# A change to a kernel

A Trainium2 kernel in raw Bass. Each change is traced through the code before it is run; then its result is given, and at the end why.

## The inputs

From the reference program:

~~~python
kernel_name = 'mk_vit_tower_cls_d1_tok_img1024_r4_82cc04'
~~~

The reference program's inputs, by name, type and shape:

~~~text
x: float32 [8, 1, 512, 256]
cls_tok: float32 [1, 1, 256]
L0_tok_w_qkv: float32 [768, 256]
L0_tok_b_qkv: float32 [768]
L0_tok_w_out: float32 [256, 256]
L0_tok_b_out: float32 [256]
L0_attn_a_params: float32 [128]
L0_attn_B_w: float32 [256, 256]
L0_attn_C_w: float32 [256, 256]
L0_attn_D: float32 [256]
L0_ffn_Wg_s: float32 [512, 256]
L0_ffn_Wu_s: float32 [512, 256]
L0_ffn_Wd_s: float32 [256, 512]
L0_ffn_Wg: float32 [8, 512, 256]
L0_ffn_Wu: float32 [8, 512, 256]
L0_ffn_Wd: float32 [8, 256, 512]
L0_ffn_Wr: float32 [8, 256]
L0_ffn_rb: float32 [8]
~~~

## The kernel

This version passes the check below. Parts that the changes do not touch are left out, as marked.

~~~python
from contextlib import ExitStack
import numpy as np
import concourse.bass as bass
from concourse import mybir
FP32 = mybir.dt.float32
BF16 = mybir.dt.bfloat16
I32 = mybir.dt.int32
U32 = mybir.dt.uint32
ALU = mybir.AluOpType
ACT = mybir.ActivationFunctionType
AX = mybir.AxisListType
P = 128
B, S, D = 8, 512, 256
DC = D // P
TT = S // P
H, HD = 16, 16
G = 4
NG = H // G
# ... lines 19 to 27 left out
E = 8
F = 512
FC = F // P
# ... lines 31 to 38 left out
def short(ap):
    return ap.bitcast(mybir.dt.float32r)
def split_products(pe, out, lhs, rhs, start, stop):
    for n, (a, b) in enumerate(((0, 0), (0, 1), (1, 0))):
        mm = pe.matmul(out, short(lhs[a]), short(rhs[b]), start=(start and n == 0), stop=(stop and n == 2))
    return mm
def places(nc, ctx):
    def sb(name, shape, dtype):
        return ctx.enter_context(nc.sbuf_tensor(name, shape, dtype))
    def pb(name, shape, dtype):
        return ctx.enter_context(nc.psum_tensor(name, shape, dtype))
    def sem(name):
        return ctx.enter_context(nc.semaphore(name))
# ... lines 52 to 54 left out
    def link(instruction, wait=True):
# ... lines 56 to 60 left out
def stage_qkv(nc, mem, dram):
    wqkv, bqk, bv = mem["wqkv"], mem["bqk"], mem["bv"]
    with ExitStack() as ctx:
        sb, pb, sem = places(nc, ctx)
        xt = mem["wu_e"][:, 0:2, :, :]
        qk_full, qk_rest = (mem["wu_e"][:, n:n + 2, :, :].rearrange("p e c n -> p (e c) n") for n in (2, 4))
        qk_parts = sb("qk_parts", [P, 4, PARTS, S], BF16)
        v_ones = sb("v_ones", [P, TT, H, VW], FP32)
# ... lines 69 to 75 stand in the diff
        before_f = sb("before_f", [P, P], FP32)
        lam = sb("lam", [P, 4], FP32)
        weights_in = sem("weights_in")
        x_in = [sem(f"x_in{n}") for n in range(2)]
# ... lines 80 to 94 left out
        block = ctx.enter_context(nc.Block())
        later_loads = mem["later_loads"] + [
            (a_col[:, :], dram["a_params"]), (sine[:, :], dram["sine"]), (b_w[:, :, :], dram["b_w"]),
            (c_T[:, :, :], dram["c_T"]), (to_planes[:, :, :], dram["to_planes"]),
            (from_planes[:, :, :], dram["from_planes"]), (before_f[:, :], dram["before"])]
        @block.gpsimd
        def _(pool):
            pool.memset(v_ones[:, :, :, :], 1.0).then_inc(ones_set, 1)
            with pool.Fori(0, B // 2) as i:
# ... lines 104 to 112 left out
        def _(sp):
# ... lines 114 to 139 left out
            for j in range(4):
                sp.wait_ge(parts_stored[j], 16 * B)
            sp.wait_ge(v_stored, 16 * B)
            sp.wait_ge(filled, 16 * 3)
        @block.tensor
        def _(pe):
# ... lines 146 to 175 left out
            pe.wait_ge(qk_out[0], B)
# ... lines 177 to 193 left out
        def _(dve):
# ... lines 195 to 199 left out
            dve.memset(mem["sin"][:, 0:1], 0.0).then_inc(lam_step, 1)
            dve.wait_ge(weights_in, 16 * len(mem["first_loads"]))
            dve.wait_ge(ones_set, 1)
            with dve.Fori(0, B // 2) as i:
                for par in range(2):
                    b = 2 * i + par
                    for j in range(4):
# ... lines 207 to 212 left out
                        dve.tensor_tensor(rest, full, parts[:, 0, :], ALU.subtract).then_inc(cut_step, 1)
# ... lines 214 to 216 left out
                        dve.tensor_tensor(parts[:, 2, :], rest, parts[:, 1, :], ALU.subtract).then_inc(cut[j], 1)
                    dve.wait_ge(v_stored, 16 * b)
                    for t in range(TT):
# ... lines 220 to 223 left out
                        dve.tensor_tensor(v_ones[:, t, :, 0:HD],
                                          v_ps[:, t // 2, t % 2, :].rearrange("p (h d) -> p h d", h=H),
                                          bv[:, :].rearrange("p (h d) -> p h d", h=H), ALU.add).then_inc(v_step, 1)
# ... lines 227 to 239 left out
def load_unit(sp, mem, dram, b, g, v_used=None):
    q_rows, k_rows, v_unit, done = mem["q_rows"], mem["k_rows"], mem["v_unit"], mem["unit_in"][g]
    for which, rows, order in ((0, q_rows, Q_PART), (1, k_rows, K_PART)):
# ... lines 243 to 251 left out
def raise_powers(pool, link, mem, scratch, k):
    cos, sin, power = mem["cos"], mem["sin"], mem["power"]
# ... lines 254 to 256 left out
    for to, part, by in ((0, cos, pc), (1, sin, ps), (2, cos, ps), (3, sin, pc)):
# ... lines 258 to 265 left out
def stage_attention(nc, mem, dram):
    ident, identb = mem["ident"], mem["identb"]
    with ExitStack() as ctx:
        sb, pb, sem = places(nc, ctx)
# ... lines 270 to 275 left out
        heads_T = sb("heads_T", [P, S], FP32)
# ... lines 277 to 297 left out
        LAST = B - 1
        KEY_JOBS = G * TT + 1
        def key_job(b, g, j):
            last = isinstance(b, int) and b == LAST and g == NG - 1
# ... lines 302 to 306 left out
        def key_bank_free(b, job):
            if job >= KEY_BANKS:
                return key_jobs_to(b, job - KEY_BANKS)
            last = max(n for n in range(NG * KEY_JOBS) if key_bank(n) == key_bank(job))
# ... lines 311 to 346 left out
        def _(pool):
            def split_max(b, g):
# ... lines 349 to 352 left out
                pool.sem_inc(split_step)
                pool.tensor_copy(max_parts[:, 0, :], rows).then_inc(max_split, 1)
                pool.wait_ge(max_split, 4 * u + 1)
                pool.tensor_tensor(neg_rest[:, :], rows, max_parts[:, 0, :], ALU.subtract).then_inc(max_split, 1)
                pool.wait_ge(max_split, 4 * u + 2)
                pool.sem_inc(split_step)
                pool.tensor_copy(max_parts[:, 1, :], neg_rest[:, :]).then_inc(max_split, 1)
                pool.wait_ge(max_split, 4 * u + 3)
                pool.tensor_tensor(max_parts[:, 2, :], neg_rest[:, :], max_parts[:, 1, :],
                                   ALU.subtract).then_inc(max_split, 1)
            def place_max(b, g):
                pool.wait_ge(key_read, max_turned(b, g))
                pool.sem_inc(split_step)
# ... lines 366 to 392 left out
        def _(sp):
# ... lines 394 to 406 left out
            sp.dma_start(mem["heads_in"][:, :, :].rearrange("p t n -> p (t n)"), dram["heads"][0, :, :]).then_inc(first_in, 16)
# ... lines 408 to 416 left out
        def _(pe):
# ... lines 418 to 460 left out
            def unit(b, g):
# ... lines 462 to 465 left out
                prev = not (isinstance(b, int) and b == 0 and g == 0)
# ... lines 467 to 502 left out
        def _(dve):
# ... lines 504 to 511 left out
            def normalise(b, g):
# ... lines 513 to 521 left out
                dve.tensor_tensor(heads[:, :, G * HD * g:G * HD * (g + 1)].rearrange("p t (h w) -> p t h w", h=G),
                                  cols[:, :, :, 0:HD],
                                  row_sum[:, :, :].unsqueeze(3).to_broadcast([P, TT, G, HD]),
                                  ALU.mult).then_inc(query_read, 1)
            def unit(b, g):
                b2, g2 = b + (g + 2) // NG, (g + 2) % NG
                ahead = not (isinstance(b2, int) and b2 > LAST)
                prev = not (isinstance(b, int) and b == 0 and g == 0)
# ... lines 530 to 546 left out
        def _(act):
            def copy_max(b, g):
# ... lines 549 to 556 left out
                act.activation(max_rows[:, :], turned_max(bank)[0:PARTS * G * TT, :], ACT.Copy).then_inc(key_read, 1)
# ... lines 558 to 562 left out
            def copy_pv(b, g):
                act.wait_ge(unit_used[g], b + 1)
                act.wait_ge(heads_turned, NG * b + g)
                act.activation(heads_T[:, :], pv[:, :], ACT.Copy).then_inc(pv_copied, 1)
# ... lines 567 to 583 left out
def top_two(dve, link, mem, probs, t):
    iota = mem["iota_e"][:, :].unsqueeze(1).to_broadcast([P, t, E])
    eq, key, least = mem["eq"][:, 0:t, :], mem["key"][:, 0:t, :], mem["least"][:, 0:t]
    for n in range(2):
# ... lines 588 to 594 left out
        if n == 0:
            link(dve.tensor_scalar(key, hot, -4.0, None, ALU.mult))
            link(dve.tensor_tensor(probs, probs, key, ALU.add))
TOP_STEPS = 14
def slot_rows(dve, link, mem, t, row_id):
    pos, picked, slot_f = mem["pos"][:, 0:t, :], mem["eq"][:, 0:t, :], mem["slot_f"]
    for n in range(2):
        link(dve.tensor_tensor(picked, mem["hot"][:, 0:t, n, :], pos, ALU.mult))
        link(dve.tensor_reduce(slot_f[:, 0:t, n], picked, AX.X, ALU.add))
# ... lines 604 to 607 left out
def shorten_weights(act, mem, n):
    w = (mem["wg_e"], mem["wu_e"])[n % 2]
    act.activation(short(mem["w_short"][:, n // 2, n % 2, :, :]), w[:, n // 2, :, :],
                   ACT.Copy).then_inc(mem["ev_cut"]["shortened"], 1)
def cut_weights(dve, mem, n):
    w, rest = ((mem["wg_e"], mem["wg_rest"]), (mem["wu_e"], mem["wu_rest"]))[n % 2]
    dve.wait_ge(mem["ev_cut"]["shortened"], n + 1)
    dve.tensor_tensor(short(rest[:, n // 2, :, :]), w[:, n // 2, :, :], mem["w_short"][:, n // 2, n % 2, :, :],
                      ALU.subtract).then_inc(mem["ev_cut"]["rest_made"], 1)
# ... lines 617 to 624 left out
    ).then_inc(mem["x_gathered"][r % FIRST_X], 16)
def stage_mix(nc, mem, dram):
    ident = mem["ident"]
# ... lines 628 to 643 stand in the diff
        probs = sb("mix_probs", [P, TT, E], FP32)
        for name, shape in (("counts", [P, E]), ("need", [P, E]), ("ends", [P, E]), ("tile_f", [P, 2, TILES])):
            mem[name] = sb(name, shape, FP32)
# ... lines 647 to 652 left out
        cls_u, cls_ud, cls_u2 = (h2[:, 1, n, :] for n in range(3))
        cls_u_T, cls_state, cls_u2_T = gate[:, 0:2, P:2 * P], gate[:, 2:4, P:2 * P], gate[:, 0:2, 2 * P:3 * P]
        cls_gate, cls_act_T = gate[:, :, 0:P], act_T[:, :, 0:P]
        turn = pb("mix_turn", [P, DC, S], FP32)
        made = pb("mix_made", [P, 2, S], FP32)
        pairs = pb("mix_pairs", [P, 2, 2, S], FP32)
        cls_ps = [pairs[:, n // 2, n % 2, :] for n in range(4)]
# ... lines 660 to 666 stand in the diff
        ev = {n: sem("mix_" + n) for n in names.split()}
        ev["acc_stored"] = mem["acc_stored"]
        block = ctx.enter_context(nc.Block())
        cos, sin = mem["cos"][:, 1:T1], mem["sin"][:, 1:T1]
        out_rows = dram["out"]
        def batches(eng, step):
            step(0, 0, False, True, True)
            with eng.Fori(0, (B - 2) // 2) as i:
                for par in range(2):
                    step(2 * i + par + 1, 1 - par, True, True, True)
            step(B - 1, 1, True, True, False)
            step(B, 0, True, False, False)
        @block.sync
        def _(sp):
# ... lines 681 to 684 left out
            def step(b, par, prev, this, nxt):
                if nxt:
                    sp.wait_ge(mem["heads_stored"], 16 * B)
                    sp.wait_ge(ev["heads_turned"], b + 1)
                    sp.dma_start(heads[:, :, :].rearrange("p t n -> p (t n)"),
                                 dram["heads"][bass.ds(b + 1, 1), :, :].rearrange("b p n -> p (b n)")
                                 ).then_inc(ev["heads_in"], 16)
                if not prev:
                    for name, rows, done in (("x_rows", cls_u2, "cls_h2"), ("out", cls_h, "cls_done")):
                        sp.wait_ge(ev[done], 2 if name == "x_rows" else 1)
                        sp.dma_start(dram[name][0:ROWS, :].rearrange("(b t) n -> b t n", t=T1)[:, 0, :],
                                     rows[0:B, :]).then_inc(ev["cls_stored"], 16)
                if this:
                    sp.wait_ge(ev["u2_done"], b + 1)
                    sp.dma_start(dram["x_rows"][bass.ds(T1 * b + 1, S), :].rearrange("(t p) n -> p t n", p=P),
                                 u2[:, :, :]).then_inc(ev["u2_stored"], 16)
                if nxt:
                    load_expert(b + 1)
                if not this:
                    sp.wait_ge(mem["tiles_listed"], 1)
                    sp.wait_ge(ev["slots_out"], 16 * (2 + 2 * TT * B))
                    for r in range(FIRST_X):
                        load_slot(sp, mem, dram, 0, r)
                if prev:
                    sp.wait_ge(ev["acc_done"], 2 * b)
                    sp.dma_start(out_rows[bass.ds(T1 * b - T1 + 1, S), :].rearrange("(t p) n -> p t n", p=P),
                                 h2[:, 1 - par, :, :]).then_inc(ev["acc_stored"], 16)
# ... lines 712 to 716 left out
        def _(pool):
            def inverse_deviation(b, which):
                pool.wait_ge(ev[f"stats{which}"], b + 1)
                pool.tensor_tensor(rstd[:, :], mv[:, :, 1], mem["minus_half"][:, 0:TT], ALU.pow).then_inc(ev[f"pow{which}"], 1)
# ... lines 721 to 733 stand in the diff
                    for n in range(2):
                        pool.indirect_dma_start(
                            out=dram["table"], in_=mem["pay"][:, 0, n, :], in_offset=None,
                            out_offset=bass.IndirectOffsetOnAxis(ap=mem["slot_i"][:, 0, n:n + 1].bitcast(U32), axis=0)
                        ).then_inc(ev["slots_out"], 16)
                if prev:
# ... lines 740 to 751 stand in the diff
                    pool.wait_ge(ev["cls_stored"], 32)
                    for r in range(FIRST_X):
                        pool.wait_ge(mem["slot_in"][r], 16)
                        pool.sem_inc(ev["scatter_begun"])
# ... lines 756 to 762 left out
            inverse_deviation(0, 1)
            batches(pool, step)
        @block.scalar
# ... lines 766 to 772 stand in the diff
                act.activation(to[:, :, :], turn[:, :, :], ACT.Copy).then_inc(ev[copied], 1)
# ... lines 774 to 781 stand in the diff
                    silu(b - 1, 1)
                if last:
                    act.wait_ge(mem["experts_in"], 16 * 3 * E)
# ... lines 785 to 794 stand in the diff
                if nxt:
                    copy_turned(heads_T, b + 1, "heads_turned", "hT_copied")
                if prev:
                    silu(b - 1, 3)
                if last:
# ... lines 800 to 821 stand in the diff
            class_copy(2, cls_u2_T, 3)
            act.wait_ge(mem["experts_in"], 16 * 3)
            for n in range(EARLY):
                shorten_weights(act, mem, n)
            act.wait_ge(ev["cls_biased"], 1)
            act.activation(cls_probs[:, :, :], cls_probs[:, :, :], ACT.Sigmoid).then_inc(ev["cls_sigmoid"], 1)
            act.wait_ge(ev["cls_up"], 1)
            act.activation(cls_gate, cls_ps[1].rearrange("p (m n) -> p m n", m=FC), ACT.Silu).then_inc(ev["cls_silu"], 1)
            batches(act, step)
        @block.tensor
        def _(pe):
            def turn_rows(rows, done):
                for c in range(DC):
                    for t in range(TT):
                        mm = pe.transpose(turn[:, c, t * P:(t + 1) * P], rows[:, t, c * P:(c + 1) * P], ident[:, :])
                mm.then_inc(ev[done], 1)
            def turn_heads(b):
                if not (isinstance(b, int) and b == 0):
                    pe.wait_ge(ev["heads_in"], 16 * b)
                turn_rows(heads, "heads_turned")
            def by_token(lhs, w, done):
                for t in range(TT):
                    for c in range(DC):
                        mm = pe.matmul(made[:, t // 2, (t % 2) * D:(t % 2 + 1) * D], lhs[:, c, t * P:(t + 1) * P],
                                       w[:, c, :], start=(c == 0), stop=(c == DC - 1))
                    if t % 2:
                        mm.then_inc(ev[done], 1)
            def project_out(b):
# ... lines 850 to 865 stand in the diff
                    for m in range(FC):
                        mm = pe.matmul(pairs[:, 0, half, (t % 2) * D:(t % 2 + 1) * D], act_T[:, m, t * P:(t + 1) * P],
                                       mem["wd_s"][:, m, :], start=(m == 0), stop=(m == FC - 1))
                mm.then_inc(ev["down_made"], 1)
            def count(j, nxt):
                pe.wait_ge(ev["chosen_done"], j + 1)
                if nxt:
                    pe.wait_ge(ev["hT_copied"], j + 3)
                pos = turn[:, 1, 0:(TT + 1) * E].rearrange("p (t e) -> p t e", e=E)
# ... lines 875 to 879 left out
            def step(b, par, prev, this, nxt):
                if this:
                    pe.wait_ge(ev["u_done"], b + 1)
                    pe.wait_ge(ev["logits_biased"], b)
                    turn_rows(u, "u_turned")
# ... lines 885 to 891 stand in the diff
                        for c in range(DC):
                            mm = pe.matmul(made[:, m, :], mem["m1_T"][:, c, m * P:(m + 1) * P], u_T[:, c, :],
# ... lines 894 to 899 stand in the diff
                if nxt:
                    turn_heads(b + 1)
                if prev:
                    shared_up(b - 1, 3)
                    if this:
                        count(b - 1, nxt)
                if this:
                    pe.wait_ge(ev["state_done"], b + 1)
                    by_token(hidden, mem["m2_T"], "y_made")
                if prev:
                    shared_down(b - 1, 0)
                    shared_down(b - 1, 1)
                if this:
                    pe.wait_ge(ev["u2_done"], b + 1)
                    pe.wait_ge(ev["counts_read"], b)
                    if nxt:
                        pe.wait_ge(ev["hT_copied"], b + 2)
                    turn_rows(u2, "u2_turned")
                if nxt:
# ... lines 919 to 924 stand in the diff
                                           mem["wr_T"][:, c, :], start=(c == 0), stop=(c == DC - 1))
                    mm.then_inc(ev["logits_made"], 1)
                    if not prev:
                        pe.wait_ge(ev["cls_done"], 1)
                    shared_up(b, 0)
# ... lines 930 to 937 left out
            def class_mix():
# ... lines 939 to 941 left out
                for m in range(2):
                    for c in range(2):
                        mm = pe.matmul(cls_ps[1][:, m * P:(m + 1) * P], mem["m1_T"][:, c, m * P:(m + 1) * P], cls_u_T[:, c, :],
# ... lines 945 to 947 left out
                class_product(2, cls_state, mem["m2_T"], D, "cls_y")
            def class_up():
# ... lines 950 to 952 left out
                class_product(0, cls_u2_T, mem["wr_T"], E, "cls_logits")
                for bank, w in ((1, mem["wg_s"]), (2, mem["wu_s"])):
                    for m in range(FC):
# ... lines 956 to 958 left out
                mm.then_inc(ev["cls_up"], 1)
            def class_down():
                pe.wait_ge(ev["cls_act"], 1)
                for m in range(FC):
                    mm = pe.matmul(cls_ps[3][:, 0:D], cls_act_T[:, m, :], mem["wd_s"][:, m, :], start=(m == 0), stop=(m == FC - 1))
# ... lines 964 to 967 left out
            class_up()
            batches(pe, step)
        @block.vector
# ... lines 971 to 977 stand in the diff
                rows = h2[:, par, 2 * half:2 * half + 2, :]
                dve.tensor_tensor(rows, pairs[:, 0, half, :].rearrange("p (t n) -> p t n", t=2), rows,
                                  ALU.add).then_inc(ev["acc_done"], 1)
            def sum_and_statistics(b, rows, term, which, link):
                product, done = (("out_made", "h_done"), ("y_made", "h2_done"))[which - 1]
                for n in range(2):
                    dve.wait_ge(ev[product], 2 * b + n + 1)
                    pair = rows[:, 2 * n:2 * n + 2, :]
                    dve.tensor_tensor(pair, made[:, n, :].rearrange("p (t n) -> p t n", t=2),
                                      pair if term is None else term, ALU.add).then_inc(ev[done], 1)
# ... lines 988 to 990 left out
                dve.sem_inc(ev["stats_ready"])
                for t in range(TT):
                    link(dve.bn_aggr(mv[:, t, :], stats[:, t, :]), wait=(t == TT - 1))
                dve.tensor_scalar(mv[:, :, 1], mv[:, :, 1], EPS, None, ALU.add).then_inc(ev[f"stats{which}"], 1)
            def normalise(b, rows, which):
                dve.wait_ge(ev[f"pow{which}"], b + 1)
                to = (u, u2)[which - 1]
                for t in range(TT):
                    last = dve.tensor_scalar(to[:, t, :], rows[:, t, :], mv[:, t, 0:1], rstd[:, t:t + 1],
                                             ALU.subtract, ALU.mult)
                last.then_inc(ev["u_done" if which == 1 else "u2_done"], 1)
            def place(j):
                link = chain(dve, ev["slot_steps"], (SLOT_STEPS + 2) * j)
                pos = turn[:, 1, 0:TT * E].rearrange("p (t e) -> p t e", e=E)
# ... lines 1005 to 1007 left out
                link(dve.tensor_tensor(mem["pos"][:, :, :], pos, mem["next_slot"][:, :].unsqueeze(1).to_broadcast([P, TT, E]),
                                       ALU.add))
                dve.tensor_tensor(mem["next_slot"][:, :], turn[:, 1, TT * E:(TT + 1) * E], mem["next_slot"][:, :],
                                  ALU.add).then_inc(ev["counts_read"], 1)
                slot_rows(dve, link, mem, TT, mem["row_id"][:, :])
                link(dve.tensor_scalar(mem["row_id"][:, :], mem["row_id"][:, :], float(T1), None, ALU.add))
                dve.tensor_copy(mem["slot_i"][:, :, :], mem["slot_f"][:, :, :]).then_inc(ev["slots_ready"], 1)
            def first_sum(b):
                dve.wait_ge(ev["ud_done"], 2 * b)
                sum_and_statistics(b, h, mem["bo_row"][:, :].unsqueeze(1).to_broadcast([P, 2, D]), 1,
                                   chain(dve, ev["ln_steps"], 4 * TT * b))
            def step(b, par, prev, this, nxt):
                scan = chain(dve, ev["scan_steps"], 7 * b)
                if prev:
                    dve.wait_ge(ev["sigmoid"], b)
                    top_two(dve, chain(dve, ev["top_steps"], TOP_STEPS * (b - 1)), mem, probs[:, :, :], TT)
                    dve.tensor_tensor(chosen[:, 0:TT, :], mem["hot"][:, :, 0, :], mem["hot"][:, :, 1, :],
                                      ALU.add).then_inc(ev["chosen_done"], 1)
                    shared_act(b - 1, 0)
                    if not this:
# ... lines 1028 to 1030 left out
                    if not this:
                        dve.wait_ge(ev["counts_read"], b)
                        list_tiles(dve, chain(dve, ev["tile_steps"], 0), mem, flat_backs)
                if not prev:
                    for n in range(EARLY):
                        cut_weights(dve, mem, n)
                if this:
                    dve.wait_ge(ev["bu_made"], b + 1)
                    dve.tensor_tensor(back[0], made[:, 0, :], cos, ALU.mult)
# ... lines 1040 to 1045 stand in the diff
                                                ALU.add, ALU.subtract))
                if this:
                    dve.tensor_tensor(back[0], state[:, 0, :], cos, ALU.mult)
# ... lines 1049 to 1055 stand in the diff
                    class_choose()
                if prev:
                    shared_act(b - 1, 2)
                    if not this:
                        cut_weights(dve, mem, 5)
                    shared_act(b - 1, 3)
                    if this:
# ... lines 1063 to 1066 left out
                if this:
                    dve.wait_ge(ev["ud_done"], 2 * b + 2)
                    sum_and_statistics(b, h2[:, par, :, :], None, 2, chain(dve, ev["ln_steps"], 4 * TT * b + 2 * TT))
                if prev:
                    shared_add(b - 1, 1 - par, 0)
                    if not this:
                        for n in (9, 10):
                            cut_weights(dve, mem, n)
                if this:
                    dve.wait_ge(ev["u2_turned"], b)
                    dve.wait_ge(ev["u2_stored"], 16 * b)
# ... lines 1078 to 1086 stand in the diff
                    for n in (2, 3):
                        cut_weights(dve, mem, n)
                if this:
                    dve.wait_ge(ev["logits_made"], b + 1)
                    dve.tensor_tensor(probs[:, :, :], turn[:, 0, 0:TT * E].rearrange("p (t e) -> p t e", e=E),
                                      mem["rb_row"][:, :].unsqueeze(1).to_broadcast([P, TT, E]),
                                      ALU.add).then_inc(ev["logits_biased"], 1)
# ... lines 1094 to 1099 stand in the diff
                cls_link(dve.bn_stats(cls_moments[:, n, :], cls_h))
                cls_link(dve.bn_aggr(cls_mv[:, n, :], cls_moments[:, n, :]))
                dve.tensor_scalar(cls_mv[:, n, 1:2], cls_mv[:, n, 1:2], EPS, None, ALU.add).then_inc(ev["cls_stats"], 1)
                dve.wait_ge(ev["cls_pow"], n + 1)
                dve.tensor_scalar(to, cls_h, cls_mv[:, n, 0:1], cls_rstd[:, n:n + 1], ALU.subtract, ALU.mult).then_inc(ev[done], 1)
            def class_mix():
                class_norm(0, cls_u, "cls_u")
                dve.wait_ge(ev["cls_u"], 1)
                cls_link(dve.tensor_tensor(cls_ud, cls_u, mem["d_row"][:, :], ALU.mult))
                cls_link(dve.tensor_tensor(cls_h, cls_h, cls_ud, ALU.add))
# ... lines 1110 to 1112 left out
                dve.tensor_tensor(cls_h, cls_h, cls_ps[2][:, 0:D], ALU.add).then_inc(ev["cls_h2"], 1)
                dve.wait_ge(ev["cls_h2"], 1)
                class_norm(1, cls_u2, "cls_h2")
            def class_bias():
                dve.wait_ge(ev["cls_logits"], 1)
                dve.tensor_tensor(cls_probs[:, 0, :], cls_ps[0][:, 0:E], mem["rb_row"][:, :], ALU.add).then_inc(ev["cls_biased"], 1)
            def class_act():
                dve.wait_ge(ev["cls_silu"], 1)
                dve.tensor_tensor(cls_act_T, cls_gate, cls_ps[2].rearrange("p (m n) -> p m n", m=FC),
                                  ALU.mult).then_inc(ev["cls_act"], 1)
# ... lines 1123 to 1135 left out
            def class_add():
                dve.wait_ge(ev["cls_down"], 1)
                dve.tensor_tensor(cls_h, cls_h, cls_ps[3][:, 0:D], ALU.add).then_inc(ev["cls_done"], 1)
# ... lines 1139 to 1163 left out
def stage_experts(nc, mem, dram):
# ... lines 1165 to 1167 left out
    with ExitStack() as ctx:
        sb, pb, sem = places(nc, ctx)
        tile_i = mem["tile_i"]
        sb("weights_place", [P, 4, E, DC, F], FP32)
        wg_rest, wu_rest, w_short, slot, x_in = (mem[n] for n in ("wg_rest", "wu_rest", "w_short", "slot", "x_in"))
        x_T = sb("x_T2", [P, 2, DC, P], FP32)
        x_rest = sb("x_rest", [P, 2, DC, P], FP32)
        gate = sb("gate", [P, 2, F], FP32)
# ... lines 1176 to 1186 left out
        ev = {n: sem("x_" + n) for n in names.split()}
# ... lines 1188 to 1197 left out
        def _(pool):
            def gather(i, r):
# ... lines 1200 to 1202 left out
                pool.sem_inc(ev["dma_begun"])
                gather_x(pool, mem, dram, r)
            def add(i, r):
                pool.wait_ge(ev["y_done"], R * i + r + 1)
                pool.wait_ge(y_added, 16 * (R * i + r))
                pool.sem_inc(ev["dma_begun"])
# ... lines 1209 to 1212 left out
            pool.wait_ge(mem["acc_stored"], 16 * B)
# ... lines 1214 to 1222 left out
        def _(pe):
# ... lines 1224 to 1230 left out
            def up(t, par, which, e):
# ... lines 1232 to 1240 left out
                mm.then_inc(ev["gate_made" if which == 0 else "up_made"], 1)
# ... lines 1242 to 1247 left out
            def down(i, r, e):
# ... lines 1249 to 1253 left out
                mm.then_inc(ev["down_made"], 1)
# ... lines 1255 to 1280 left out
        def _(act):
            def silu(t, par):
                act.wait_ge(ev["gate_made"], t + 1)
                if not (isinstance(t, int) and t == 0):
                    act.wait_ge(ev["acts_done"], t - 1)
                act.activation(gate[:, par, :], ps_up[:, par, 0, :], ACT.Silu).then_inc(ev["silu"], 1)
            def body(i, last):
                for r in range(R):
# ... lines 1289 to 1292 left out
                    act.wait_ge(ev["down_made"], t)
                    act.activation(acts_T[:, :, :], ps_a[:, :].rearrange("p (m n) -> p m n", m=FC),
                                   ACT.Copy).then_inc(ev["aT_copied"], 1)
# ... lines 1296 to 1300 left out
        def _(dve):
            def copy_x(t, par):
# ... lines 1303 to 1306 left out
                dve.tensor_copy(short(x_T[:, par, :, :]), turned).then_inc(ev["xT_copied"], 1)
                dve.wait_ge(ev["xT_copied"], t + 1)
                dve.tensor_tensor(short(x_rest[:, par, :, :]), turned, x_T[:, par, :, :], ALU.subtract).then_inc(ev["x_cut"], 1)
            def act(t, par):
# ... lines 1311 to 1314 left out
                dve.tensor_tensor(acts[:, par, :], gate[:, par, :], ps_up[:, par, 1, :], ALU.mult).then_inc(ev["acts_done"], 1)
            def weigh(i, r):
                dve.wait_ge(ev["down_made"], R * i + r + 1)
                if not (isinstance(i, int) and i == 0 and r < 2):
                    dve.wait_ge(y_added, 16 * (R * i + r - 1))
                dve.tensor_scalar(y[:, r % 2, :], ps_y[:, r % 2, 0:D], slot[:, r, 1:2].bitcast(FP32), None,
                                  ALU.mult).then_inc(ev["y_done"], 1)
# ... lines 1322 to 1385 left out
def program(nc, dram):
    with ExitStack() as ctx:
        sb, _, sem = places(nc, ctx)
        mem = {"experts_in": sem("experts_in"), "heads_stored": sem("heads_stored"), "acc_stored": sem("acc_stored"),
               "ev_cut": {n: sem("weights_" + n) for n in ("shortened", "rest_made")},
               "tiles_listed": sem("tiles_listed"), "slot_in": [sem(f"slot_in{r}") for r in range(RING)],
               "x_gathered": [sem(f"x_gathered{r}") for r in range(FIRST_X)]}
        def row(name):
            return dram[name].to_broadcast([P, dram[name].shape[1]])
        kept = {
            "ident": ([P, P], dram["ident"]), "bo_row": ([P, D], row("bo")), "d_row": ([P, D], row("d")),
            "wo_T": ([P, DC, D], dram["wo_T"]), "wr_T": ([P, DC, E], dram["wr_T"]), "rb_row": ([P, E], row("rb")),
            "wg_s": ([P, DC, F], dram["wg_s"]), "wu_s": ([P, DC, F], dram["wu_s"]), "wd_s": ([P, FC, D], dram["wd_s"]),
# ... lines 1399 to 1403 left out
        others = (
                ("identb", [P, P], BF16), ("before", [P, P], BF16), ("all_ones", [P, P], BF16), ("ones_e", [P, E], FP32),
                ("m1_T", [P, DC, D], FP32), ("m2_T", [P, 2, D], FP32), ("cos", [P, T1], FP32), ("sin", [P, T1], FP32),
# ... lines 1407 to 1412 left out
        for name, shape, dtype in (("ident", [P, P], FP32), ("wd_e", [P, E, FC, D], FP32), ("tile_i", [P, 2, TILES], I32),
                                   ("slot", [P, RING, 2], I32), ("x_in", [P, FIRST_X, D], FP32)):
            mem[name] = sb("k_" + name, shape, dtype)
        with ExitStack() as later:
            for name in ("wg_rest", "wu_rest"):
                mem[name] = later.enter_context(nc.sbuf_tensor(name, [P, E, DC, F], FP32))
            mem["w_short"] = later.enter_context(nc.sbuf_tensor("w_short", [P, E, 2, DC, F], FP32))
        until_cut = ctx.enter_context(ExitStack())
        for name in ("wg_e", "wu_e"):
            mem[name] = until_cut.enter_context(nc.sbuf_tensor("k_" + name, [P, E, DC, F], FP32))
        until_mixed = ctx.enter_context(ExitStack())
        sb2, _, _ = places(nc, until_mixed)
# ... lines 1425 to 1436 stand in the diff
        mem["q_rows"], mem["k_rows"] = rows[:, 0:NG, :, :], rows[:, NG:2 * NG, :, :]
        mem["probs"] = mem["wu_e"][:, :, :, :]
        mem["heads"] = mem["wd_e"][:, 2, :, :]
# ... lines 1440 to 1443 left out
        with ExitStack() as first:
            sb1, _, _ = places(nc, first)
            for name, shape in (("wqkv", [P, DC, 3 * D]), ("bqk", [P, 4]), ("bv", [P, D])):
                mem[name] = sb1("k_" + name, shape, FP32)
# ... lines 1448 to 1456 left out
def kernel(**inputs):
# ... lines 1458 to 1464 left out
    for name, shape, dtype in (
            ("qk", (B, 2, PARTS, D, S), BF16), ("v", (B, P, TT * H * VW), FP32), ("heads", (B, P, TT * D), FP32),
# ... lines 1467 to 1472 left out
~~~

## The check

Each version is built for the chip and then run in the instruction-level simulator with its race detector on. The run must end, and the outputs must be finite and agree with the reference within bounds. A version can fail by a data race, a semaphore race, a deadlock, NaN or inf, wrong values, a read of memory that it has not written, or a refusal by the build. The simulator fills memory that was never written with NaN and refuses most reads of bytes that still belong to an earlier tile.

## Change 1, to the kernel above

~~~diff
--- before.py
+++ after.py
@@ -69,7 +69,7 @@
         qk_ps = pb("qk_ps", [P, 4, S], FP32)
         v_ps = pb("v_ps", [P, 2, 2, D], FP32)
         fold_ps = pb("fold_ps", [P, 2, S], FP32)
-        b_w, c_T = mem["mix_ud"][:, 0:2, :], mem["mix_ud"][:, 2:4, :]
+        b_w, c_T = mem["mix_u2"][:, 0:2, :], mem["mix_u2"][:, 2:4, :]
         to_planes, from_planes = mem["mix_u"][:, 0:2, :], mem["mix_u"][:, 2:4, :]
         a_col = sb("a_col", [P, 1], FP32)
         sine = sb("sine", [P, P], FP32)
@@ -628,16 +628,19 @@
     with ExitStack() as ctx:
         sb, pb, sem = places(nc, ctx)
         heads = mem["heads_in"]
-        h, u, ud, u2 = (mem["mix_" + n] for n in ("h", "u", "ud", "u2"))
+        h, u, u2 = (mem["mix_" + n] for n in ("h", "u", "u2"))
         by_feature = "p (c t) n -> p c (t n)"
-        heads_T, u_T, state, hidden, u2_T = (mem["mix_" + n][:, :, :].rearrange(by_feature, c=DC)
-                                             for n in ("heads_T", "u_T", "state", "hidden", "u2_T"))
+        heads_T, u_T, u2_T = (mem["mix_" + n][:, :, :].rearrange(by_feature, c=DC) for n in ("heads_T", "u_T", "u2_T"))
+        state, hidden = u_T, u_T
+        u2_short = sb("mix_u2_short", [P, DC, S], FP32)
+        u2_rest = sb("mix_u2_rest", [P, DC, S], FP32)
+        wg_short, wu_short, wg_rest, wu_rest = (mem[n] for n in ("wg_short", "wu_short", "wg_left", "wu_left"))
         h2 = sb("mix_h2", [P, 2, TT, D], FP32)
         backs = (mem["x_in"][:, :, :].rearrange("p (n t) d -> p n (t d)", n=2), sb("mix_back", [P, 2, S], FP32))
         back = [backs[n // 2][:, n % 2, :] for n in range(4)]
         flat_backs = [part.rearrange("p n s -> p (n s)") for part in (backs[0], backs[1][:, :, :])]
         gate = sb("mix_gate", [P, FC, S], FP32)
-        act_T = sb("mix_act_T", [P, FC, S], FP32)
+        act_T = gate
         stats = sb("mix_stats", [P, TT, 6], FP32)
         mv = sb("mix_mv", [P, TT, 2], FP32)
         rstd = sb("mix_rstd", [P, TT], FP32)
@@ -660,7 +663,7 @@
         names = ("heads_in heads_turned hT_copied out_made h_done stats1 pow1 u_done ud_done u_turned uT_copied "
                  "bu_made state_done y_made h2_done stats2 pow2 u2_done u2_turned u2T_copied logits_made "
                  "logits_biased sigmoid chosen_done counts_made counts_read slots_ready slots_out "
-                 "gate_made gate_done act_done down_made acc_done u2_stored "
+                 "gate_made gate_done act_done down_made acc_done u2_stored u2_shortened u2_cut shared_shortened shared_cut "
                  "cls_stats cls_pow cls_u cls_turned cls_copied cls_y cls_h2 cls_logits cls_biased cls_sigmoid "
                  "cls_up cls_silu cls_act cls_down cls_done cls_slots cls_stored "
                  "cls_steps tile_steps scatter_begun stats_ready ln_steps scan_steps top_steps slot_steps")
@@ -721,13 +724,14 @@
             def step(b, par, prev, this, nxt):
                 if this:
                     pool.wait_ge(ev["u_done"], b + 1)
-                    pool.tensor_tensor(ud[:, :, :], u[:, :, :], mem["d_row"][:, :].unsqueeze(1).to_broadcast([P, TT, D]),
-                                       ALU.mult).then_inc(ev["ud_done"], 1)
-                    pool.wait_ge(ev["ud_done"], 2 * b + 1)
                     if prev:
                         pool.wait_ge(ev["acc_stored"], 16 * (b - 1))
                         pool.wait_ge(ev["cls_stored"], 32)
-                    pool.tensor_tensor(h2[:, par, :, :], ud[:, :, :], h[:, :, :], ALU.add).then_inc(ev["ud_done"], 1)
+                        pool.wait_ge(ev["chosen_done"], b)
+                    pool.tensor_tensor(h2[:, par, :, :], u[:, :, :], mem["d_row"][:, :].unsqueeze(1).to_broadcast([P, TT, D]),
+                                       ALU.mult).then_inc(ev["ud_done"], 1)
+                    pool.wait_ge(ev["ud_done"], 2 * b + 1)
+                    pool.tensor_tensor(h2[:, par, :, :], h2[:, par, :, :], h[:, :, :], ALU.add).then_inc(ev["ud_done"], 1)
                     inverse_deviation(b, 2)
                 if not prev:
                     pool.wait_ge(ev["cls_slots"], 1)
@@ -740,12 +744,15 @@
                     pool.wait_ge(ev["slots_ready"], b)
                     pool.sem_inc(ev["scatter_begun"])
                     for t in range(TT):
+                        if t == TT - 1 and nxt:
+                            inverse_deviation(b + 1, 1)
+                            pool.sem_inc(ev["scatter_begun"])
                         for n in range(2):
                             pool.indirect_dma_start(
                                 out=dram["table"], in_offset=None, in_=mem["pay"][:, t, n, :],
                                 out_offset=bass.IndirectOffsetOnAxis(
                                     ap=mem["slot_i"][:, t, n:n + 1].bitcast(U32), axis=0)).then_inc(ev["slots_out"], 16)
-                if nxt:
+                elif nxt:
                     inverse_deviation(b + 1, 1)
                 if not this:
                     pool.wait_ge(ev["u2_stored"], 16 * B)
@@ -766,7 +773,7 @@
         def _(act):
             def silu(j, m):
                 act.wait_ge(ev["gate_made"], FC * j + m + 1)
-                act.wait_ge(ev["act_done"], FC * j)
+                act.wait_ge(ev["down_made"], 2 * j)
                 act.activation(gate[:, m, :], pairs[:, m % 2, 0, :], ACT.Silu).then_inc(ev["gate_done"], 1)
             def copy_turned(to, b, turned, copied):
                 act.wait_ge(ev[turned], b + 1)
@@ -774,8 +781,12 @@
             def class_copy(n, to, bank):
                 act.wait_ge(ev["cls_turned"], n + 1)
                 act.activation(to, cls_ps[bank][:, 0:D].rearrange("p (c n) -> p c n", c=2), ACT.Copy).then_inc(ev["cls_copied"], 1)
+            def shorten_turned(b):
+                act.wait_ge(ev["u2_turned"], b + 1)
+                act.activation(short(u2_short[:, :, :]), turn[:, :, :], ACT.Copy).then_inc(ev["u2_shortened"], 1)
             def step(b, par, prev, this, nxt):
                 if this:
+                    act.wait_ge(ev["y_made"], 2 * b)
                     copy_turned(u_T, b, "u_turned", "uT_copied")
                 last = this and not nxt
                 if prev:
@@ -785,10 +796,14 @@
                     shorten_weights(act, mem, 2)
                     act.wait_ge(ev["out_made"], 2 * B)
                     shorten_weights(act, mem, 3)
+                if not this:
+                    act.wait_ge(ev["u2_stored"], 16 * B)
+                    act.wait_ge(ev["logits_made"], B)
+                    for n in (10, 11):
+                        shorten_weights(act, mem, n)
                 if prev:
                     silu(b - 1, 2)
                 if last:
-                    act.wait_ge(ev["bu_made"], B)
                     act.wait_ge(ev["ud_done"], 2 * B)
                     for n in (4, 5, 6):
                         shorten_weights(act, mem, n)
@@ -800,22 +815,20 @@
                     act.wait_ge(ev["state_done"], B)
                     shorten_weights(act, mem, 7)
                     act.wait_ge(ev["y_made"], 2 * B)
-                    for n in (8, 9, 10):
+                    for n in (8, 9):
                         shorten_weights(act, mem, n)
                 if this:
                     copy_turned(u2_T, b, "u2_turned", "u2T_copied")
+                    shorten_turned(b)
                     act.wait_ge(ev["logits_biased"], b + 1)
                     act.activation(probs[:, :, :], probs[:, :, :], ACT.Sigmoid).then_inc(ev["sigmoid"], 1)
-                if last:
-                    for n in (11, 12):
-                        shorten_weights(act, mem, n)
-                if this:
                     silu(b, 0)
                 if not this:
-                    act.wait_ge(ev["u2_stored"], 16 * B)
-                    act.wait_ge(ev["logits_made"], B)
-                    for n in (13, 14, 15):
+                    act.wait_ge(ev["gate_made"], FC * B)
+                    for n in range(12, 16):
                         shorten_weights(act, mem, n)
+            for to, w in ((wg_short, mem["wg_s"]), (wu_short, mem["wu_s"])):
+                act.activation(short(to[:, :, :]), w[:, :, :], ACT.Copy).then_inc(ev["shared_shortened"], 1)
             class_copy(0, cls_u_T, 0)
             class_copy(1, cls_state, 1)
             copy_turned(heads_T, 0, "heads_turned", "hT_copied")
@@ -850,16 +863,21 @@
                 pe.wait_ge(ev["hT_copied"], b + 1)
                 pe.wait_ge(ev["h2_done"], 2 * b)
                 by_token(heads_T, mem["wo_T"], "out_made")
-            def shared_up(j, m):
+            def shared_up(j, m, which=(0, 1)):
                 if m == 0:
                     pe.wait_ge(ev["acc_done"], 2 * j)
+                    pe.wait_ge(ev["u2_cut"], j + 1)
+                    pe.wait_ge(ev["shared_cut"], 2)
                 elif m >= 2:
                     pe.wait_ge(ev["act_done"], FC * j + m - 1)
-                for n, w in enumerate((mem["wg_s"], mem["wu_s"])):
+                for n in which:
+                    w_short, w_rest = ((wg_short, wg_rest), (wu_short, wu_rest))[n]
                     for c in range(DC):
-                        mm = pe.matmul(pairs[:, m % 2, n, :], w[:, c, m * P:(m + 1) * P], u2_T[:, c, :],
-                                       start=(c == 0), stop=(c == DC - 1))
-                mm.then_inc(ev["gate_made"], 1)
+                        mm = split_products(pe, pairs[:, m % 2, n, :],
+                                            (w_short[:, c, m * P:(m + 1) * P], w_rest[:, c, m * P:(m + 1) * P]),
+                                            (u2_short[:, c, :], u2_rest[:, c, :]), start=(c == 0), stop=(c == DC - 1))
+                if 1 in which:
+                    mm.then_inc(ev["gate_made"], 1)
             def shared_down(j, half):
                 pe.wait_ge(ev["act_done"], FC * j + FC)
                 for t in (2 * half, 2 * half + 1):
@@ -885,7 +903,7 @@
                 if prev:
                     if not this:
                         count(b - 1, nxt)
-                    shared_up(b - 1, 1)
+                    shared_up(b - 1, 1, (0,) if this else (0, 1))
                 if this:
                     pe.wait_ge(ev["uT_copied"], b + 1)
                     for m in range(2):
@@ -894,6 +912,8 @@
                                            start=(c == 0), stop=(c == DC - 1))
                     mm.then_inc(ev["bu_made"], 1)
                 if prev:
+                    if this:
+                        shared_up(b - 1, 1, (1,))
                     shared_up(b - 1, 2)
                 if not prev:
                     class_down()
@@ -919,6 +939,7 @@
                     project_out(b + 1)
                 if this:
                     pe.wait_ge(ev["u2T_copied"], b + 1)
+                    pe.wait_ge(ev["u2_shortened"], b + 1)
                     for t in range(TT):
                         for c in range(DC):
                             mm = pe.matmul(turn[:, 0, t * E:(t + 1) * E], u2_T[:, c, t * P:(t + 1) * P],
@@ -971,7 +992,6 @@
         def _(dve):
             def shared_act(j, m):
                 dve.wait_ge(ev["gate_done"], FC * j + m + 1)
-                dve.wait_ge(ev["down_made"], 2 * j)
                 dve.tensor_tensor(act_T[:, m, :], gate[:, m, :], pairs[:, m % 2, 1, :], ALU.mult).then_inc(ev["act_done"], 1)
             def shared_add(j, par, half):
                 dve.wait_ge(ev["down_made"], 2 * j + half + 1)
@@ -1040,6 +1060,7 @@
                     scan(dve.tensor_tensor(back[1], made[:, 1, :], sin, ALU.mult), wait=False)
                     dve.tensor_tensor(back[2], made[:, 1, :], cos, ALU.mult)
                     scan(dve.tensor_tensor(back[3], made[:, 0, :], sin, ALU.mult))
+                    dve.wait_ge(ev["y_made"], 2 * b)
                     scan(dve.tensor_tensor_scan(state[:, 0, :], back[0], back[1], mem["state0"][:, 0:1],
                                                 ALU.add, ALU.add), wait=False)
                     scan(dve.tensor_tensor_scan(state[:, 1, :], back[2], back[3], mem["state0"][:, 1:2],
@@ -1049,7 +1070,6 @@
                     scan(dve.tensor_tensor(back[1], state[:, 1, :], sin, ALU.mult), wait=False)
                     dve.tensor_tensor(back[2], state[:, 0, :], sin, ALU.mult)
                     scan(dve.tensor_tensor(back[3], state[:, 1, :], cos, ALU.mult))
-                    dve.wait_ge(ev["y_made"], 2 * b)
                     scan(dve.tensor_tensor(hidden[:, 0, :], back[0], back[1], ALU.subtract), wait=False)
                     dve.tensor_tensor(hidden[:, 1, :], back[2], back[3], ALU.add).then_inc(ev["state_done"], 1)
                 if not prev:
@@ -1078,9 +1098,16 @@
                     normalise(b, h2[:, par, :, :], 2)
                 if prev:
                     shared_add(b - 1, 1 - par, 1)
-                else:
+                if this:
+                    dve.wait_ge(ev["u2_shortened"], b + 1)
+                    dve.wait_ge(ev["gate_made"], FC * b)
+                    dve.wait_ge(ev["u2T_copied"], b + 1)
+                    dve.tensor_tensor(short(u2_rest[:, :, :]), u2_T[:, :, :], u2_short[:, :, :],
+                                      ALU.subtract).then_inc(ev["u2_cut"], 1)
+                if not prev:
                     class_place()
                     class_add()
+                    cut_shared()
                 if nxt:
                     first_sum(b + 1)
                 if this and not nxt:
@@ -1094,6 +1121,11 @@
                 if nxt:
                     dve.wait_ge(ev["u_turned"], b + 1)
                     normalise(b + 1, h, 1)
+            def cut_shared():
+                dve.wait_ge(ev["cls_up"], 1)
+                for n, (to, part, w) in enumerate(((wg_rest, wg_short, mem["wg_s"]), (wu_rest, wu_short, mem["wu_s"]))):
+                    dve.wait_ge(ev["shared_shortened"], n + 1)
+                    dve.tensor_tensor(short(to[:, :, :]), w[:, :, :], part[:, :, :], ALU.subtract).then_inc(ev["shared_cut"], 1)
             cls_link = chain(dve, ev["cls_steps"], 0)
             cls_link(dve.memset(chosen[:, TT, :], 0.0))
             def class_norm(n, to, done):
@@ -1425,12 +1457,16 @@
         sb2("short_place", [P, EARLY, DC, F], FP32)
         kinds = {name: (shape, FP32) for name, (shape, _) in kept.items()}
         kinds.update((name, (shape, dtype)) for name, shape, dtype in others)
-        for name in ("heads_in", "mix_heads_T", "mix_h", "mix_u_T", "mix_ud", "mix_state", "mix_hidden", "mix_u", "mix_u2",
-                     "mix_u2_T"):
+        kinds["wg_short"] = kinds["wu_short"] = kinds["wg_s"]
+        for name in ("heads_in", "mix_heads_T", "mix_h", "mix_u_T", "mix_u", "mix_u2", "mix_u2_T"):
             kinds[name] = ([P, TT, D], FP32)
-        order = ("heads_in", "mix_heads_T", "mix_h", "mix_u_T", "mix_ud", "mix_state", "mix_hidden", "bo_row", "d_row", "wo_T",
-                 "m1_T", "m2_T", "mix_u", "cos", "sin", "mix_u2", "mix_u2_T")
+        order = ("heads_in", "mix_heads_T", "mix_h", "mix_u", "bo_row", "d_row", "wo_T", "cos", "sin", "mix_u_T",
+                 "m1_T", "m2_T", "mix_u2", "mix_u2_T", "wg_short", "wu_short", "wg_s", "wu_s", "wr_T", "rb_row")
         for name in order + tuple(name for name in kinds if name not in order):
+            if name == "wg_s":
+                with ExitStack() as alias:
+                    for left in ("wg_left", "wu_left"):
+                        mem[left] = alias.enter_context(nc.sbuf_tensor("k_" + left, *kinds[name]))
             if name not in mem:
                 mem[name] = sb2("k_" + name, *kinds[name])
         rows = mem["wg_e"][:, :, :, :].bitcast(BF16).rearrange("p g c (a s) -> p g (c a) s", s=S)
~~~

### Trace

1. Hunks in order.
- qkv: `b_w, c_T` move from `mix_ud` to `mix_u2`.
- mix tiles: `ud` is gone, `state, hidden = u_T, u_T`, `act_T = gate`; `u2_short` and `u2_rest` are new, and so are local weight names.
- Semaphores `u2_shortened`, `u2_cut`, `shared_shortened`, `shared_cut` are added.
- Pool: u*d goes straight into `h2[:, par]`, with a `chosen_done` wait; `inverse_deviation(b + 1, 1)` moves before the last scatter pair.
- ACT: `silu` waits `down_made`; `shorten_turned` is new; the `shorten_weights` schedule is redistributed; shared weights are shortened at the start.
- PE: `shared_up` uses split float32r products and may be split by `which`; logits wait `u2_shortened`.
- DVE: `shared_act` loses a wait, the `y_made` wait moves up, and the u2 cut and `cut_shared` are new.
- program: the order of kept tiles changes, and `wg_left`/`wu_left` are aliases.

2. Layout. After `later` closes, `wg_e` and `wu_e` retake 64 KiB, so `w_short` block n sits at n*4096 bytes past `wu_e`. The schedule implies EARLY = 2 (the next index is 2), though its line is left out. The blocks become: 0,1 short_place; 2 heads_in; 3 heads_T; 4 mix_h; 5 mix_u; 6 bo_row 1024 + d_row 1024 + wo_T 2048; 7 cos and sin, 2052 each, which spill at least 8 bytes into 8; 8 u_T; 9 m1_T + m2_T; 10 u2; 11 u2_T; 12 wg_short; 13 wu_short; 14 wg_s; 15 wu_s. From 8 on, each block also takes the tail of the tile before it.

3. Is each block dead when shortened? Last step, b=7:
- 4, 5, 6 wait `ud_done` 16, so Pool has read u, h and d_row. `copy_turned(u_T)` earlier on ACT waited `u_turned` 8, and block 3 waited `out_made` 16, which covers wo_T. bo_row was read before `u_done`. Dropping `bu_made` is harmless, since u_T is no longer in 4 to 6.
- 7 waits `state_done` 8, after all reads of cos and sin.
- 8 and 9 wait `y_made` 16: hidden (u_T), m1_T and m2_T are read, and the sin tail too.

4. Step b=8: 10 and 11 wait `u2_stored` 128 and `logits_made` 8. Does DVE's cut of b=7 still read `u2_T`? `silu(7, 1)` stands before them on ACT and waits `gate_made` 30. PE reached that only past `pe.wait_ge(ev["u2_cut"], j + 1)` = 8, so the read is over. Blocks 12 to 15 wait `gate_made` 32, the last `shared_up(7, 3)` product. Increments of `shortened` stay in order 0..15, as `cut_weights` needs.

5. Could a DVE cut now wait on a shortening that needs DVE later? Some cut calls are left out. The printed ones are those of `range(EARLY)` at b=0, 2,3 at b=7, then 5 after `shared_act(7, 2)`, then 9,10 after `shared_add(7, .., 0)`. Shortening 10 needs only work of b=7 and `silu(7, 1)`. Shortening 12 needs `gate_made` 32, which needs `act_done` 30 (m=0,1), all before cut 5. No printed cycle.

6. Aliases `wg_left`, `wu_left`: opened just before `wg_s` and closed, so `wg_s` and `wu_s`, next in order with the same shape, land on them exactly. `cut_shared` is therefore an in-place elementwise subtraction. Who still needs the full values? ACT's shortening is waited by `shared_shortened` n+1; PE `class_up` by `cls_up` 1. `shared_up` no longer reads `wg_s`. No other reader is printed. Both parts are written through `short(...)` as float32r, and `split_products` reads them so.

7. `u2_short`: written at b after `u2_turned` b+1. PE issues that turn after `shared_up(b-1, 3)`, and matmuls complete in program order, so the old readers are finished. `u2_rest`: the DVE write waits `gate_made` 4b (b=0: 0; b=3: 12; b=7: 28), exactly the products of b-1. RAW: DVE waits `u2_shortened` and `u2T_copied` b+1. PSUM `turn`: the second ACT read is closed before logits overwrite bank 0 by `pe.wait_ge(ev["u2_shortened"], b + 1)`, and every later turn or count follows on PE.

8. Does the new u2 cut deadlock? DVE at b has already done `normalise` and both `shared_add`s, so PE can turn u2, ACT can copy, and DVE continues. PE's wait for `u2_cut` comes after `project_out(b + 1)` and logits; neither is awaited by the cut. At b=0 PE waits `cls_done`, then `shared_cut` 2. DVE reaches `class_add` after `class_down`, already issued, then `cut_shared`; `cls_up` is long complete. No cycle.

9. `act_T = gate`. DVE multiplies in place after `gate_done`. ACT's next write of `gate[:, m]` waits `down_made` 2j: j=0: 0; j=1: 2; j=7: 14, both downs of j-1. The wait removed from `shared_act` is implied through `gate_done`. First trip: does `silu(0, 0)` overwrite `cls_act_T` under `class_down`? It needs `gate_made` 1, issued after `pe.wait_ge(ev["cls_done"], 1)`, and that follows `cls_down`. The class sub-ranges 0:P, P:2P, 2P:3P stay disjoint.

10. `u_T` as state and hidden. State is written after `bu_made` b+1, so PE is finished with u_T, and after `y_made` 2b. Hidden overwrites state after the linked `back[3]`, the last reader of state, has been waited on; `back[2]` precedes it in the strict FIFO. ACT's next copy into u_T waits `y_made` 2b, the products of b-1.

11. Splitting `shared_up(b-1, 1)`: the gate half goes to pairs[1,0], then bu into `made`, then the up half, and only then `gate_made`. ACT's copy of u_T precedes `silu(b-1, 1)`, so bu does not need it. Even if the unseen `shared_act(b-1, 1)` stands before DVE's `bu_made` wait, bu needs only DVE work of the previous step. No cycle.

12. Pool. `h2[:, par]` is written after `acc_stored` 16(b-1) and, for par=1 at b=1, after `cls_stored` 32, which frees the class rows. The second op waits `ud_done` 2b+1, so the consecutive-Pool-instruction hazard in the Trainium skill's GPSIMD page is covered. `chosen_done` b comes at the start of DVE's step b, needing only `sigmoid` b. DVE's reuse of u and h waits `ud_done` 2(b+1) in `first_sum`.

13. The early `inverse_deviation(b + 1, 1)` waits `stats1` b+2, made in DVE's step b after `place(b - 1)`. That place cannot await the last scatter of the same batch, which itself needs `slots_ready` b. `elif nxt` pairs with `if prev`, so b=0 gets one call and b=1..6 one each. No printed line waits on `scatter_begun`, so its extra increment changes no printed threshold.

14. Space: kept tiles go from ten of 4096 to seven plus two, a loss of 4096 bytes. In mix, `act_T` (8192) is exchanged for two tiles of 4096. No growth. In qkv, `mix_u2` is unused until mix as far as printed.

15. Weighing: no fault follows from the printed lines. The riskiest access is the in-place `cut_shared` over `wg_s`; `dve.wait_ge(ev["cls_up"], 1)` with the `shared_shortened` waits closes it, and `shared_cut` 2 guards PE. What remains is in the left-out cut calls and unseen users of removed tiles. The forecast is that the version passes.

Verdict before the run: it passes the check (chance of passing: 87 in 100).

### Result

The version passed the check. It also gave the right result on a Trainium2 chip.

## Why change 1 passed

A near version failed with a data race:

~~~text
PsumBankConflict: PSUM bank conflict (core 0): DVE READ(mix_turn) and the earlier Activation READ(mix_turn) both use PSUM bank 0, partitions 0-31, and nothing orders them: the earlier instruction is Activation instruction #626 and engine DVE is only synchronized with Activation instructions through #625.
Prior Instruction I-4006 : ACT Activation wait:S[mix_u2_turned]>=1 out=[dt.float32@k_mix_u2_T_set:[[1024, 128], [1, 1024]]] in=[dt.float32@mix_turn_set:[[1024, 128], [1, 1024]], 0, 1, 0] func=ActivationFunctionType.Copy  update:S[mix_u2T_copied]++1
[cut]
~~~

From that version to this one:

~~~diff
--- before.py
+++ after.py
@@ -819,6 +819,6 @@
                         shorten_weights(act, mem, n)
                 if this:
+                    copy_turned(u2_T, b, "u2_turned", "u2T_copied")
                     shorten_turned(b)
-                    copy_turned(u2_T, b, "u2_turned", "u2T_copied")
                     act.wait_ge(ev["logits_biased"], b + 1)
                     act.activation(probs[:, :, :], probs[:, :, :], ACT.Sigmoid).then_inc(ev["sigmoid"], 1)
@@ -940,5 +940,5 @@
                 if this:
                     pe.wait_ge(ev["u2T_copied"], b + 1)
-                    pe.wait_ge(ev["u2_cut"], b + 1)
+                    pe.wait_ge(ev["u2_shortened"], b + 1)
                     for t in range(TT):
                         for c in range(DC):
@@ -1102,5 +1102,6 @@
                     dve.wait_ge(ev["u2_shortened"], b + 1)
                     dve.wait_ge(ev["gate_made"], FC * b)
-                    dve.tensor_tensor(short(u2_rest[:, :, :]), turn[:, :, :], u2_short[:, :, :],
+                    dve.wait_ge(ev["u2T_copied"], b + 1)
+                    dve.tensor_tensor(short(u2_rest[:, :, :]), u2_T[:, :, :], u2_short[:, :, :],
                                       ALU.subtract).then_inc(ev["u2_cut"], 1)
                 if not prev:
~~~

The easiest place to break is PSUM `turn`, from which ACT now reads the turned u2 twice per batch, in `copy_turned(u2_T, ...)` and then `shorten_turned(b)`. The Trainium skill's PSUM page states the deciding rule: two engines must not access one bank and quadrant at the same time, reads against reads included.

The near version shortened first and copied second. DVE waited on `u2_shortened` and then took `turn[:, :, :]` as an input of its cut. Nothing ordered that read with ACT's later copy. The message names that copy, I-4006 (Activation #626, updating `mix_u2T_copied`), with DVE synchronized only through #625, likely the shortening. The clash is in bank 0, partitions 0-31.

Here the cut reads `u2_T[:, :, :]` from SBUF, so DVE no longer touches `turn` for it. `dve.wait_ge(ev["u2T_copied"], b + 1)` orders that SBUF read behind the copy's write. With no DVE read left to protect, PE need not wait for `u2_cut` before the logits overwrite bank 0. `pe.wait_ge(ev["u2_shortened"], b + 1)`, together with the `u2T_copied` wait, covers both ACT reads.

This version also gave the right result on the chip. The near version on a chip: not run; by the PSUM page, an overlap there raises `PSUM_COLLISION` and can return wrong data.

The trace in hindsight. The forecast was right. Step 7 decided it: it closed both inputs of the cut with `u2_shortened` and `u2T_copied`, and closed the overwrite of `turn` with PE's `u2_shortened` wait. It did not spell out that DVE keeps off bank 0 while ACT reads it. Step 2 took EARLY = 2 from the schedule, and steps 5 and 11 rested on left-out cut calls and the unseen place of `shared_act(b-1, 1)`. The pass shows that no fault the check can find came from them; it does not confirm the value of EARLY itself.

To carry over. When a PSUM tile gains a second reader, check every pair of engines touching that bank, reads against reads too, and check that the waits together cover the last access on the other engine, not only the first.
